# A change to a kernel

A Trainium2 kernel in Tile for eight cores. Each change is traced through the code before it is run; then its result is given, and at the end why.

## The inputs

From the reference program:

~~~python
kernel_name = 'mk_cond_seq_d2_seqx_r2_06de17'
~~~

The reference program's inputs, by name, type and shape, before any split over the cores:

~~~text
x: bfloat16 [8, 512, 512]
cond_2048: bfloat16 [8, 1024]
mask_BxSx1_fk1: bfloat16 [8, 512, 1]
L0_cond_ln_w: bfloat16 [512]
L0_cond_ln_b: bfloat16 [512]
L0_cond_Wq: bfloat16 [512, 512]
L0_cond_bq: bfloat16 [512]
L0_cond_Wk: bfloat16 [512, 512]
L0_cond_bk: bfloat16 [512]
L0_cond_Wv: bfloat16 [512, 512]
L0_cond_bv: bfloat16 [512]
L0_cond_W_emb: bfloat16 [1024, 1024]
L0_cond_b_emb: bfloat16 [1024]
L0_cond_ln2_w: bfloat16 [512]
L0_cond_ln2_b: bfloat16 [512]
L0_cond_W_out: bfloat16 [512, 512]
L0_cond_b_out: bfloat16 [512]
L1_cond_ln_g: bfloat16 [512]
L1_cond_ln_b: bfloat16 [512]
L1_cond_ada_w: bfloat16 [1536, 1024]
L1_cond_ada_b: bfloat16 [1536]
L1_cond_in_proj_w: bfloat16 [2048, 512]
L1_cond_conv_w: bfloat16 [1024, 4]
L1_cond_conv_b: bfloat16 [1024]
L1_cond_x_proj_w: bfloat16 [96, 1024]
L1_cond_dt_proj_w: bfloat16 [1024, 64]
L1_cond_dt_proj_b: bfloat16 [1024]
L1_cond_A_log: bfloat16 [1024, 16]
L1_cond_D_param: bfloat16 [1024]
L1_cond_out_proj_w: bfloat16 [512, 1024]
~~~

## The kernel

This version passes the check below.

~~~python
import concourse.bass as bass
import concourse.tile as tile
from concourse import mybir
from concourse.masks import make_identity
BF = mybir.dt.bfloat16
F32 = mybir.dt.float32
AF = mybir.ActivationFunctionType
ALU = mybir.AluOpType
AX = mybir.AxisListType
ET = mybir.EngineType
CORES = ("core_a", "core_b", "hbm")
EPS = 1e-5
N = 16
HALF = 256
NSPLIT = 3
REP = 48
NDA = 6
SET_EXP = "natural_log_exp_and_others"
def input_shard_spec():
    return {
        "x": (CORES, None, None),
        "cond_2048": (CORES, None),
        "mask_BxSx1_fk1": (CORES, None, None),
    }
def kernel(tc: tile.TileContext, ins: dict, outs: list) -> None:
    nc = tc.nc
    engines = {ET.Activation, ET.PE, ET.DVE, ET.Pool, ET.SP}
    with (
        tc.sbuf_pool(name="keep", bufs=1) as keep,
        tc.tile_pool(name="dr", bufs=1, space=bass.MemoryType.DRAM) as dr,
        tc.psum_pool(name="ps0", bufs=1) as ps0,
    ):
        with tc.sbuf_pool(name="early", bufs=1) as early, tc.psum_pool(name="ps", bufs=8) as ps:
            with tc.manual_schedule(engines=engines):
                env = front(tc, nc, ins, keep, early, ps, ps0, dr)
        with (
            tc.sbuf_pool(name="late", bufs=1, reuse_waits="tile") as late,
            tc.psum_pool(name="ps2", bufs=1, reuse_waits="tile") as ps2,
        ):
            with tc.manual_schedule(engines=engines):
                back(tc, nc, outs[0], keep, late, ps2, ps0, dr, env)
class Env:
    pass
def front(tc, nc, ins, keep, early, ps, ps0, dr):
    V, S, G, PE, SY = nc.vector, nc.scalar, nc.gpsimd, nc.tensor, nc.sync
    def mm_tile(shape, dt=F32, name="mm"):
        return ps.tile(shape, dt, name=name, tag="mm", bufs=7)
    x_sb = early.tile([128, 4, 512], BF, name="x_sb")
    x_ap = ins["x"].rearrange("b (i p) d -> p (b i) d", p=128)
    for i in range(4):
        (SY if i % 2 == 0 else S).dma_start(out=x_sb[:, i, :], in_=x_ap[:, i, :])
    rows_a = early.tile([16, 128], BF, name="rows_a")
    def vec_rows(eng, dst, nm):
        eng.dma_start(out=dst, in_=ins[nm].rearrange("(r f) -> r f", f=128))
    def row(nm, name, eng, lo=0, hi=512):
        t = early.tile([1, hi - lo], BF, name=name)
        eng.dma_start(out=t[:], in_=ins[nm][lo:hi].rearrange("(o f) -> o f", o=1))
        return t
    def load_w(nm, eng, kt, f):
        t = early.tile([128, kt, f], BF, name="w_" + nm)
        eng.dma_start(out=t[:], in_=ins[nm].rearrange("(k p) f -> p k f", p=128))
        return t
    vec_rows(SY, rows_a[0:4, :], "L0_cond_ln_w")
    vec_rows(S, rows_a[4:8, :], "L0_cond_ln_b")
    S.preload_act_table_set(SET_EXP)
    SY.dma_start(out=rows_a[8:16, :], in_=ins["cond_2048"].rearrange("b (r f) -> (b r) f", f=128))
    wk = load_w("L0_cond_Wk", SY, 4, 512)
    kv_rows = early.tile([2, 512], BF, name="kv_rows")
    kb_rows = early.tile([2, 512], BF, name="kb_rows")
    warm = early.tile([128, 512], BF, name="warm")
    V.memset(warm[:], 0.0)
    V.memset(kv_rows[:], 1.0)
    V.memset(kb_rows[:], 1.0)
    mrow = early.tile([1, 512], BF, name="mrow")
    mcol_bf = early.tile([128, 4], BF, name="mcol_bf")
    G.dma_start(out=mrow[:], in_=ins["mask_BxSx1_fk1"].rearrange("b t o -> (b o) t"))
    G.dma_start(out=kb_rows[1:2, :], in_=ins["L0_cond_bk"].rearrange("(o f) -> o f", o=1))
    G.dma_start(out=mcol_bf[:], in_=ins["mask_BxSx1_fk1"].rearrange("b (i p) o -> p (b i o)", p=128))
    wv = load_w("L0_cond_Wv", SY, 4, 512)
    bvB = early.tile([128, 512], BF, name="bvB")
    SY.dma_start(out=bvB[:], in_=ins["L0_cond_bv"][0:512].partition_broadcast(128))
    wq = load_w("L0_cond_Wq", SY, 4, 512)
    convw = early.tile([128, 8, 4], BF, name="convw")
    SY.dma_start(out=convw[:], in_=ins["L1_cond_conv_w"].rearrange("(e p) j -> p e j", p=128))
    bq_row = row("L0_cond_bq", "bq_row", SY)
    row_specs = [("L0_cond_b_emb", 8), ("L0_cond_ln2_w", 4), ("L0_cond_ln2_b", 4), ("L1_cond_ln_g", 4),
                 ("L1_cond_ln_b", 4), ("L1_cond_ada_b", 12), ("L1_cond_conv_b", 8), ("L1_cond_D_param", 8)]
    nb = sum(r for _, r in row_specs)
    rows_b = early.tile([nb, 128], BF, name="rows_b")
    off_b, o = {}, 0
    for nm, r in row_specs:
        off_b[nm] = (o, o + r)
        o += r
    for nm, _ in row_specs:
        vec_rows(SY, rows_b[off_b[nm][0]:off_b[nm][1], :], nm)
    wemb = load_w("L0_cond_W_emb", SY, 8, 1024)
    bo_row = row("L0_cond_b_out", "bo_row", SY)
    wout0 = load_w("L0_cond_W_out", SY, 4, 512)
    alog = early.tile([128, 8, N], BF, name="alog")
    SY.dma_start(out=alog[:], in_=ins["L1_cond_A_log"].rearrange("(e p) n -> p e n", p=128))
    dtw_n = early.tile([128, 8, 64], BF, name="dtw_n")
    SY.dma_start(out=dtw_n[:], in_=ins["L1_cond_dt_proj_w"].rearrange("(e p) r -> p e r", p=128))
    dtwT = keep.tile([97, 1024], BF, name="dtwT")
    V.memset(dtwT[64:96, :], 0.0)
    SY.dma_start(out=dtwT[96:97, :], in_=ins["L1_cond_dt_proj_b"].rearrange("(o f) -> o f", o=1))
    gate_row = early.tile([1, 512], BF, name="gate_row")
    SY.dma_start(out=gate_row[:], in_=ins["L1_cond_ada_b"][1024:1536].rearrange("(o f) -> o f", o=1))
    adaT = early.tile([128, 8, 1024], BF, name="adaT")
    adaG = early.tile([128, 8, 512], BF, name="adaG")
    SY.dma_start_transpose(out=adaT[:], in_=ins["L1_cond_ada_w"][0:1024, :])
    SY.dma_start_transpose(out=adaG[:], in_=ins["L1_cond_ada_w"][1024:1536, :])
    winT = keep.tile([128, 4, 2048], BF, name="winT")
    SY.dma_start_transpose(out=winT[:, :, 0:1024], in_=ins["L1_cond_in_proj_w"][0:1024, :])
    xpT = keep.tile([128, 8, 96], BF, name="xpT")
    SY.dma_start_transpose(out=xpT[:], in_=ins["L1_cond_x_proj_w"][:, :])
    SY.dma_start_transpose(out=winT[:, :, 1024:2048], in_=ins["L1_cond_in_proj_w"][1024:2048, :])
    ident = keep.tile([128, 128], BF, name="ident")
    make_identity(nc, ident[:])
    nhalf = keep.tile([128, 4], F32, name="nhalf")
    V.memset(nhalf[:], -0.5)
    eps_c = keep.tile([128, 1], F32, name="eps_c")
    V.memset(eps_c[:], EPS)
    ones_row = early.tile([1, 128], BF, name="ones_row")
    V.memset(ones_row[:], 1.0)
    ind2 = early.tile([128, 2], BF, name="ind2")
    V.memset(ind2[:], 0.0)
    V.memset(ind2[0:64, 0:1], 1.0)
    V.memset(ind2[64:128, 1:2], 1.0)
    att_bd = early.tile([128, 4, 128], BF, name="att_bd")
    G.memset(att_bd[:], 0.0)
    mcol = early.tile([128, 4], F32, name="mcol")
    G.tensor_copy(out=mcol[:], in_=mcol_bf[:])
    G.tensor_scalar(out=kv_rows[0:1, :], in0=mrow[:], scalar1=-1.0, scalar2=1.0e6, op0=ALU.add, op1=ALU.mult)
    xin = keep.tile([128, 8, 515], BF, name="xin")
    G.memset(xin[:, :, 0:3], 0.0)
    xd = keep.tile([97, 512], BF, name="xd")
    G.memset(xd[96:97, :], 1.0)
    pw = ps0.tile([128, 512], F32, name="pw", tag="acc", bufs=1)
    def fill(n):
        for _ in range(n):
            PE.matmul(pw[:], lhsT=warm[:, 0:128], rhs=warm[:], start=True, stop=True)
    fill(10)
    def stats(src, name):
        st = early.tile([128, 6], F32, name=name + "_st", tag="st", bufs=4)
        V.bn_stats(out=st[:], in_=src)
        mv = early.tile([128, 2], F32, name=name + "_mv", tag="mv", bufs=8)
        V.bn_aggr(out=mv[:], in_=st[:])
        return mv
    def rstd_act(mv, name):
        r = early.tile([128, 1], F32, name=name + "_r", tag="rstd", bufs=8)
        S.activation(out=r[:], in_=mv[:, 1:2], func=AF.Ln, bias=eps_c[:])
        S.activation(out=r[:], in_=r[:], func=AF.Exp, scale=-0.5)
        return r
    def rstd_pool(mv, name):
        r = early.tile([128, 1], F32, name=name + "_r", tag="rstd", bufs=8)
        V.tensor_scalar_add(out=mv[:, 1:2], in0=mv[:, 1:2], scalar1=EPS)
        G.tensor_tensor(out=r[:], in0=mv[:, 1:2], in1=nhalf[:, 0:1], op=ALU.pow)
        return r
    def hat(dst, src, mv, r):
        V.tensor_scalar(out=dst, in0=src, scalar1=mv[:, 0:1], scalar2=r[:], op0=ALU.subtract, op1=ALU.mult)
    xhat = early.tile([128, 4, 512], BF, name="xhat", tag="t2")
    xnT = early.tile([128, 4, 512], BF, name="xnT")
    pend = []
    for i in range(4):
        mv = stats(x_sb[:, i, :], f"ln1_{i}")
        pend.append((mv, rstd_act(mv, f"ln1_{i}")))
        if i >= 1:
            hat(xhat[:, i - 1, :], x_sb[:, i - 1, :], *pend[i - 1])
    hat(xhat[:, 3, :], x_sb[:, 3, :], *pend[3])
    pa = mm_tile([128, 16], BF, name="pa")
    PE.transpose(out=pa[:], in_=rows_a[:], identity=ident[0:16, 0:16])
    cols_a = keep.tile([128, 16], F32, name="cols_a")
    S.copy(out=cols_a[:], in_=pa[:])
    pts = [mm_tile([128, 512], BF, name="pt") for k in range(4)]
    for i in range(4):
        for k in range(4):
            PE.transpose(out=pts[k][:, i * 128:(i + 1) * 128], in_=xhat[:, i, k * 128:(k + 1) * 128], identity=ident[:])
        fill(3 if i < 3 else 4)
    for k in range(4):
        if k % 2 == 0:
            S.activation(out=xnT[:, k, :], in_=pts[k][:], func=AF.Identity, scale=cols_a[:, k:k + 1], bias=cols_a[:, 4 + k:5 + k])
        else:
            V.tensor_scalar(out=xnT[:, k, :], in0=pts[k][:], scalar1=cols_a[:, k:k + 1], scalar2=cols_a[:, 4 + k:5 + k],
                            op0=ALU.mult, op1=ALU.add)
    cnd = cols_a[:, 8:16]
    sg = keep.tile([128, 8], F32, name="sg")
    S.activation(out=sg[:], in_=cnd, func=AF.Exp, scale=-1.0)
    V.tensor_scalar_add(out=sg[:], in0=sg[:], scalar1=1.0)
    V.reciprocal(out=sg[:], in_=sg[:])
    sc_bf = keep.tile([128, 8], BF, name="sc_bf")
    V.tensor_tensor(out=sc_bf[:], in0=cnd, in1=sg[:], op=ALU.mult)
    dw = keep.tile([128, 8, 4, 128], BF, name="dw")
    dD = keep.tile([128, 8, 128], BF, name="dD")
    def conv_diag(e):
        G.tensor_tensor(out=dw[:, e], in0=ident[:].unsqueeze(1).to_broadcast([128, 4, 128]),
                        in1=convw[:, e, :].unsqueeze(2).to_broadcast([128, 4, 128]), op=ALU.mult)
    ek = early.tile([128, 4, 512], BF, name="ek", tag="t1")
    ksum = keep.tile([128, 4], F32, name="ksum")
    for j in range(4):
        pk = mm_tile([128, 512], name="pk")
        for k in range(4):
            PE.matmul(pk[:], lhsT=wk[:, k, j * 128:(j + 1) * 128], rhs=xnT[:, k, :], start=(k == 0), stop=False)
        PE.matmul(pk[:], lhsT=kb_rows[:, j * 128:(j + 1) * 128], rhs=kv_rows[:], start=False, stop=True)
        nm = early.tile([128, 1], F32, name="nm", tag="nm", bufs=4)
        V.tensor_reduce(out=nm[:], in_=pk[:], axis=AX.X, op=ALU.max, negate=True)
        S.activation(out=ek[:, j, :], in_=pk[:], func=AF.Exp, bias=nm[:], accum_out=ksum[:, j:j + 1])
    sc_rep = early.tile([128, 8, 128], BF, name="sc_rep")
    v_sb = early.tile([128, 4, 512], BF, name="v_sb")
    def values(i):
        pv = mm_tile([128, 512], name="pv")
        for k in range(4):
            PE.matmul(pv[:], lhsT=xnT[:, k, i * 128:(i + 1) * 128], rhs=wv[:, k, :], start=(k == 0), stop=(k == 3))
        V.tensor_tensor(out=v_sb[:, i, :], in0=pv[:], in1=bvB[:], op=ALU.add)
    ekT = early.tile([128, 4, 512], BF, name="ekT")
    def keys_t(i):
        pt = mm_tile([128, 512], BF, name="pt")
        for j in range(4):
            PE.transpose(out=pt[:, j * 128:(j + 1) * 128], in_=ek[:, j, i * 128:(i + 1) * 128], identity=ident[:])
        S.activation(out=ekT[:, i, :], in_=pt[:], func=AF.Copy, scale=mcol[:, i:i + 1])
    eq = early.tile([128, 4, 512], BF, name="eq", tag="t3")
    eqT = early.tile([128, 4, 512], BF, name="eqT")
    def queries(i):
        pq = mm_tile([128, 512], name="pq")
        for k in range(4):
            PE.matmul(pq[:], lhsT=xnT[:, k, i * 128:(i + 1) * 128], rhs=wq[:, k, :], start=(k == 0), stop=False)
        PE.matmul(pq[:], lhsT=ones_row[:], rhs=bq_row[:], start=False, stop=True)
        qm = early.tile([128, 8], F32, name="qm", tag="qm", bufs=2)
        pq3 = pq[:].rearrange("p (h d) -> p h d", d=64)
        V.tensor_reduce(out=qm[:], in_=pq3, axis=AX.X, op=ALU.max)
        qs = early.tile([128, 8, 64], F32, name="qs", tag="f32tmp", bufs=4)
        V.tensor_tensor(out=qs[:], in0=pq3, in1=qm[:].unsqueeze(2).to_broadcast([128, 8, 64]), op=ALU.subtract)
        S.activation(out=eq[:, i, :], in_=qs[:].rearrange("p h d -> p (h d)"), func=AF.Exp)
    rqs = {}
    def query_sums(hf):
        p = mm_tile([128, 2, 8], name="pqs")
        for q in range(2):
            i = 2 * hf + q
            for j in range(4):
                PE.matmul(p[:, q, 2 * j:2 * j + 2], lhsT=eqT[:, j, i * 128:(i + 1) * 128], rhs=ind2[:], start=True, stop=True)
        rq = early.tile([128, 2, 8], F32, name="rq", tag="rq", bufs=2)
        V.reciprocal(out=rq[:], in_=p[:])
        rqs[hf] = rq
    def queries_t(i):
        pt = mm_tile([128, 512], BF, name="pt")
        for j in range(4):
            PE.transpose(out=pt[:, j * 128:(j + 1) * 128], in_=eq[:, i, j * 128:(j + 1) * 128], identity=ident[:])
        S.copy(out=eqT[:, :, i * 128:(i + 1) * 128], in_=pt[:].rearrange("p (j t) -> p j t", j=4))
    for e in range(6):
        conv_diag(e)
    G.tensor_copy(out=sc_rep[:], in_=sc_bf[:].unsqueeze(2).to_broadcast([128, 8, 128]))
    for e in range(6, 8):
        conv_diag(e)
    values(0)
    queries(0)
    for i in range(4):
        keys_t(i)
    values(1)
    queries(1)
    values(2)
    queries_t(0)
    queries(2)
    values(3)
    queries_t(1)
    queries(3)
    queries_t(2)
    rk = keep.tile([128, 4], F32, name="rk")
    V.reciprocal(out=rk[:], in_=ksum[:])
    patt = mm_tile([128, 4, 128], name="patt")
    for j in range(4):
        for i in range(4):
            PE.matmul(patt[:, j, :], lhsT=ekT[:, i, j * 128:(j + 1) * 128], rhs=v_sb[:, i, j * 128:(j + 1) * 128],
                      start=(i == 0), stop=(i == 3))
    for lo in (0, 64):
        V.tensor_tensor(out=att_bd[lo:lo + 64, :, lo:lo + 64], in0=patt[lo:lo + 64, :, lo:lo + 64],
                        in1=rk[lo:lo + 64, :].unsqueeze(2).to_broadcast([64, 4, 64]), op=ALU.mult)
    queries_t(3)
    query_sums(0)
    pb = mm_tile([128, nb], BF, name="pb")
    PE.transpose(out=pb[:], in_=rows_b[:], identity=ident[0:nb, 0:nb])
    cols_b = keep.tile([128, nb], F32, name="cols_b")
    S.copy(out=cols_b[:], in_=pb[:])
    def colb(nm, a=0, b=None):
        lo, hi = off_b[nm]
        return cols_b[:, lo + a:(hi if b is None else lo + b)]
    def g_add1(ap):
        G.tensor_scalar(out=ap, in0=ap, scalar1=1.0, scalar2=1.0, op0=ALU.add, op1=ALU.mult)
    def cond_product(w, name):
        p = mm_tile([128, 8, REP], name=name)
        for m in range(8):
            for k in range(8):
                PE.matmul(p[:, m, :], lhsT=w[:, k, m * 128:(m + 1) * 128], rhs=sc_rep[:, k, 0:REP],
                          start=(k == 0), stop=(k == 7))
        return p[:, :, 0]
    pe_ = cond_product(wemb, "pe_")
    emb = keep.tile([128, 8], F32, name="emb")
    s2 = keep.tile([128, 4], F32, name="s2")
    b2 = keep.tile([128, 4], F32, name="b2")
    V.tensor_tensor(out=emb[:], in0=pe_, in1=colb("L0_cond_b_emb"), op=ALU.add)
    g_add1(emb[:, 0:4])
    G.tensor_tensor(out=s2[:], in0=emb[:, 0:4], in1=colb("L0_cond_ln2_w"), op=ALU.mult)
    G.tensor_tensor(out=b2[:], in0=emb[:, 0:4], in1=colb("L0_cond_ln2_b"), op=ALU.mult)
    G.tensor_tensor(out=b2[:], in0=b2[:], in1=emb[:, 4:8], op=ALU.add)
    yhat = early.tile([128, 4, 512], BF, name="yhat", tag="t2")
    yns = {}
    def attend(i, rstd):
        py = mm_tile([128, 512], name="py")
        for j in range(4):
            PE.matmul(py[:, j * 128:(j + 1) * 128], lhsT=eqT[:, j, i * 128:(i + 1) * 128], rhs=att_bd[:, j, :],
                      start=True, stop=True)
        y = early.tile([128, 512], BF, name="y", tag="y", bufs=2)
        V.tensor_tensor(out=y[:].rearrange("p (h d) -> p h d", d=64), in0=py[:].rearrange("p (h d) -> p h d", d=64),
                        in1=rqs[i // 2][:, i % 2, :].unsqueeze(2).to_broadcast([128, 8, 64]), op=ALU.mult)
        mv = stats(y[:], f"ln2_{i}")
        yns[i] = (y[:], mv, rstd(mv, f"ln2_{i}"))
    Aneg = keep.tile([128, 8, N], F32, name="Aneg")
    S.activation(out=Aneg[:], in_=alog[:], func=AF.Exp)
    attend(0, rstd_act)
    attend(1, rstd_act)
    query_sums(1)
    S.preload_act_table_set("silu_and_others")
    hat(yhat[:, 0, :], *yns[0])
    hat(yhat[:, 1, :], *yns[1])
    pad = cond_product(adaT, "pad")
    x1 = keep.tile([128, 4, 512], F32, name="x1")
    x1h = early.tile([128, 4, 512], BF, name="x1h", tag="t1")
    hT = early.tile([128, 4, 512], BF, name="hT", tag="t3")
    xn3T = keep.tile([128, 4, 512], BF, name="xn3T")
    pos, x1s = {}, {}
    def resid_start(i):
        pos[i] = mm_tile([128, 512], name="po")
        PE.matmul(pos[i][:], lhsT=ident[:], rhs=x_sb[:, i, :], start=True, stop=False)
        PE.matmul(pos[i][:], lhsT=ones_row[:], rhs=bo_row[:], start=False, stop=False)
    def hidden(hf):
        pt = mm_tile([128, 4, HALF], BF, name="pt")
        for k in range(4):
            for q in range(2):
                i = 2 * hf + q
                PE.transpose(out=pt[:, k, q * 128:(q + 1) * 128], in_=yhat[:, i, k * 128:(k + 1) * 128], identity=ident[:])
        for k in range(4):
            S.activation(out=hT[:, k, hf * HALF:(hf + 1) * HALF], in_=pt[:, k, :], func=AF.Silu,
                         scale=s2[:, k:k + 1], bias=b2[:, k:k + 1])
    def resid(i, now=True):
        po = pos[i]
        for k in range(4):
            PE.matmul(po[:], lhsT=hT[:, k, i * 128:(i + 1) * 128], rhs=wout0[:, k, :], start=False, stop=(k == 3))
        if now:
            resid_stats(i)
    def resid_stats(i):
        po = pos[i]
        mv = stats(po[:], f"ln3_{i}")
        x1s[i] = (mv, rstd_pool(mv, f"ln3_{i}"))
    def x1hat(i, eng):
        mv, r = x1s[i]
        if eng is V:
            hat(x1h[:, i, :], pos[i][:], mv, r)
        else:
            nmr = early.tile([128, 1], F32, name="nmr", tag="nmr", bufs=2)
            G.tensor_scalar(out=nmr[:], in0=mv[:, 0:1], scalar1=r[:], scalar2=-1.0, op0=ALU.mult, op1=ALU.mult)
            S.activation(out=x1h[:, i, :], in_=pos[i][:], func=AF.Identity, scale=r[:], bias=nmr[:])
    def keep_x1(i):
        S.copy(out=x1[:, i, :], in_=pos[i][:])
    s3 = keep.tile([128, 4], F32, name="s3")
    b3 = keep.tile([128, 4], F32, name="b3")
    def modulate(hf):
        pt = [mm_tile([128, 2, HALF], BF, name="pt") for _ in range(2)]
        for k in range(4):
            for q in range(2):
                i = 2 * hf + q
                PE.transpose(out=pt[k % 2][:, k // 2, q * 128:(q + 1) * 128], in_=x1h[:, i, k * 128:(k + 1) * 128], identity=ident[:])
        return pt
    def modulate_evac(hf, pt, both):
        tsl = slice(hf * HALF, (hf + 1) * HALF)
        for k in range(4):
            if both and k % 2 == 0:
                S.activation(out=xn3T[:, k, tsl], in_=pt[k % 2][:, k // 2, :], func=AF.Identity, scale=s3[:, k:k + 1], bias=b3[:, k:k + 1])
            else:
                V.tensor_scalar(out=xn3T[:, k, tsl], in0=pt[k % 2][:, k // 2, :], scalar1=s3[:, k:k + 1], scalar2=b3[:, k:k + 1],
                                op0=ALU.mult, op1=ALU.add)
    gate = keep.tile([128, 512], BF, name="gate")
    def make_gate():
        pg = ps0.tile([128, 512], F32, name="pg", tag="acc", bufs=1)
        for k in range(8):
            PE.matmul(pg[:], lhsT=sc_rep[:, k, :], rhs=adaG[:, k, :], start=(k == 0), stop=False)
        PE.matmul(pg[:], lhsT=ones_row[:], rhs=gate_row[:], start=False, stop=True)
        return lambda: S.copy(out=gate[:], in_=pg[:])
    hidden(0)
    G.tensor_tensor(out=dD[:], in0=ident[:].unsqueeze(1).to_broadcast([128, 8, 128]),
                    in1=colb("L1_cond_D_param").unsqueeze(2).to_broadcast([128, 8, 128]), op=ALU.mult)
    attend(2, rstd_pool)
    attend(3, rstd_pool)
    resid_start(0)
    resid_start(1)
    hat(yhat[:, 2, :], *yns[2])
    hat(yhat[:, 3, :], *yns[3])
    ada = keep.tile([128, 8], F32, name="ada")
    V.tensor_tensor(out=ada[:], in0=pad, in1=colb("L1_cond_ada_b", 0, 8), op=ALU.add)
    g_add1(ada[:, 4:8])
    G.tensor_tensor(out=s3[:], in0=ada[:, 4:8], in1=colb("L1_cond_ln_g"), op=ALU.mult)
    G.tensor_tensor(out=b3[:], in0=ada[:, 4:8], in1=colb("L1_cond_ln_b"), op=ALU.mult)
    G.tensor_tensor(out=b3[:], in0=b3[:], in1=ada[:, 0:4], op=ALU.add)
    resid(0)
    resid(1)
    hidden(1)
    resid_start(2)
    resid_start(3)
    pdw = mm_tile([64, 1024], BF, name="pdw")
    for e in range(8):
        PE.transpose(out=pdw[:, e * 128:(e + 1) * 128], in_=dtw_n[:, e, :], identity=ident[:])
    x1hat(0, V)
    x1hat(1, V)
    S.copy(out=dtwT[0:64, :], in_=pdw[:])
    pm = modulate(0)
    modulate_evac(0, pm, True)
    resid(2)
    resid(3, False)
    u = keep.tile([128, 8, 512], BF, name="u")
    sz = keep.tile([128, 8, 512], BF, name="sz")
    B_t = keep.tile([128, 4, N], BF, name="B_t")
    def in_proj(alloc, e2, hf, eng):
        t0 = hf * HALF
        pi = alloc([128, 2, HALF], name="pi")
        for q in range(2):
            e = 2 * e2 + q
            for k in range(4):
                PE.matmul(pi[:, q, :], lhsT=winT[:, k, e * 128:(e + 1) * 128], rhs=xn3T[:, k, t0:t0 + HALF],
                          start=(k == 0), stop=(k == 3))
        dst = xin[:, 2 * e2:2 * e2 + 2, 3 + t0:3 + t0 + HALF]
        if eng is V:
            return [("V", lambda: V.tensor_copy(out=dst, in_=pi[:]))]
        return [("S", lambda: S.copy(out=dst, in_=pi[:]))]
    def conv(alloc, e2, hf, func):
        t0 = hf * HALF
        pc = alloc([128, 2, HALF], name="pc")
        for q in range(2):
            e = 2 * e2 + q
            for j in range(4):
                PE.matmul(pc[:, q, :], lhsT=dw[:, e, j, :], rhs=xin[:, e, t0 + j:t0 + j + HALF],
                          start=(j == 0), stop=(j == 3))
        return [("S", lambda e=2 * e2 + q, q=q: S.activation(
            out=u[:, e, t0:t0 + HALF], in_=pc[:, q, :], func=func, bias=colb("L1_cond_conv_b", e, e + 1))) for q in range(2)]
    def z_proj(alloc, e2, hf, func):
        t0 = hf * HALF
        pz = alloc([128, 2, HALF], name="pz")
        for q in range(2):
            e = 2 * e2 + q
            for k in range(4):
                PE.matmul(pz[:, q, :], lhsT=winT[:, k, 1024 + e * 128:1024 + (e + 1) * 128], rhs=xn3T[:, k, t0:t0 + HALF],
                          start=(k == 0), stop=(k == 3))
        return [("S", lambda: S.activation(out=sz[:, 2 * e2:2 * e2 + 2, t0:t0 + HALF], in_=pz[:], func=func))]
    def x_proj(alloc, hf):
        t0 = hf * HALF
        px = alloc([96, HALF], name="px")
        for e in range(8):
            PE.matmul(px[:], lhsT=xpT[:, e, :], rhs=u[:, e, t0:t0 + HALF], start=(e == 0), stop=(e == 7))
        return [("V", lambda: V.tensor_copy(out=xd[0:96, t0:t0 + HALF], in_=px[:]))]
    def b_cols(alloc, hf):
        pB = alloc([128, 2, 32], BF, name="pB")
        for q in range(2):
            tb = 2 * hf + q
            PE.transpose(out=pB[:, q, :], in_=xd[64:96, tb * 128:(tb + 1) * 128], identity=ident[64:96, 64:96])
        return [("V", lambda: V.tensor_copy(out=B_t[:, 2 * hf:2 * hf + 2, :], in_=pB[:, :, 0:16]))]
    def run(fs):
        for _, f in fs:
            f()
    run(in_proj(mm_tile, 0, 0, V))
    run(in_proj(mm_tile, 1, 0, S))
    resid_stats(3)
    x1hat(2, V)
    x1hat(3, S)
    G.tensor_scalar(out=Aneg[:], in0=Aneg[:], scalar1=-1.0, scalar2=1.0, op0=ALU.mult, op1=ALU.mult)
    run(conv(mm_tile, 0, 0, AF.Silu))
    keep_x1(0)
    run(in_proj(mm_tile, 2, 0, V))
    run(conv(mm_tile, 1, 0, AF.Silu))
    keep_x1(1)
    run(in_proj(mm_tile, 3, 0, V))
    run(conv(mm_tile, 2, 0, AF.Silu))
    run(conv(mm_tile, 3, 0, AF.Silu))
    keep_x1(2)
    keep_x1(3)
    run(z_proj(mm_tile, 0, 0, AF.Silu))
    run(x_proj(mm_tile, 0))
    dt_sb = keep.tile([128, 8, 512], F32, name="dt_sb")
    def dt_proj(alloc, e2, hf):
        t0 = hf * HALF
        pd = alloc([128, 2, HALF], name="pd")
        for q in range(2):
            e = 2 * e2 + q
            PE.matmul(pd[:, q, :], lhsT=dtwT[:, e * 128:(e + 1) * 128], rhs=xd[:, t0:t0 + HALF], start=True, stop=True)
        return [("S", lambda: S.activation(out=dt_sb[:, 2 * e2:2 * e2 + 2, t0:t0 + HALF], in_=pd[:], func=AF.Softplus))]
    env = Env()
    env.__dict__.update({k: v for k, v in locals().items() if k != "env"})
    env.cscr = [dr.tile([N, HALF], BF, name=f"cscr{hf}") for hf in range(2)]
    SY.dma_start(out=env.cscr[0][:], in_=xd[80:96, 0:HALF])
    run(b_cols(mm_tile, 0))
    pm = modulate(1)
    S.preload_act_table_set("softplus")
    for e2 in range(4):
        run(dt_proj(mm_tile, e2, 0))
    S.preload_act_table_set(SET_EXP)
    modulate_evac(1, pm, False)
    env.gate_evac = make_gate()
    return env
def back(tc, nc, out, keep, late, ps, ps0, dr, env):
    V, S, G, PE, SY = nc.vector, nc.scalar, nc.gpsimd, nc.tensor, nc.sync
    ident, xd, B_t, Aneg, dt_sb, u, sz, dD, gate, x1 = (
        getattr(env, k) for k in ("ident", "xd", "B_t", "Aneg", "dt_sb", "u", "sz", "dD", "gate", "x1"))
    def mm_tile(shape, dt=F32, name="mm"):
        return ps.tile(shape, dt, name=name, tag="mm", bufs=2)
    def acc_tile(shape, dt=F32, name="acc"):
        return ps0.tile(shape, dt, name=name, tag="acc", bufs=1)
    turn = [0]
    def any_tile(shape, dt=F32, name="any"):
        turn[0] += 1
        return (acc_tile if turn[0] % 2 else mm_tile)(shape, dt, name=name)
    dB = late.tile([128, 4, N, 128], BF, name="dB")
    Cb = late.tile([128, N, 512], BF, name="Cb")
    dA_bufs = [late.tile([128, 1024], F32, name=f"dA{r}") for r in range(NDA)]
    yz = late.tile([128, 8, 512], BF, name="yz")
    hl = late.tile([128, 8, N], BF, name="hl")
    cw = late.tile([128, 8, N], BF, name="cw")
    ex0 = late.tile([128, 8, N], F32, name="ex0")
    mine = late.tile([128, 4, 512], BF, name="mine")
    every = [late.tile([128, 8, 512], BF, name=f"every{g}")[:] for g in range(2)]
    every.insert(0, env.winT[:].rearrange("p k f -> p (k f)").rearrange("p (r f) -> p r f", r=8))
    E0 = 8 - NSPLIT
    woT = late.tile([128, 8, 512], BF, name="woT")
    def clear_first(b):
        G.memset(b[:].rearrange("p (n t) -> p n t", t=HALF)[:, :, 0:1], 0.0)
    def load_c(hf):
        t0 = hf * HALF
        for h in range(2):
            SY.dma_start(out=Cb[:, 8 * h:8 * h + 8, t0:t0 + HALF], in_=env.cscr[hf][8 * h:8 * h + 8, :].partition_broadcast(128))
    def diag_b(eng, tb, g):
        eng.tensor_tensor(out=dB[:, tb, 4 * g:4 * g + 4, :], in0=ident[:].unsqueeze(1).to_broadcast([128, 4, 128]),
                          in1=B_t[:, tb, 4 * g:4 * g + 4].unsqueeze(2).to_broadcast([128, 4, 128]), op=ALU.mult)
    dtuT = {}
    dtus = {}
    def make_dtu(eng, gi):
        e, t0, tl = groups[gi]
        dtu = late.tile([128, HALF], BF, name="dtu", tag="dtu", bufs=4)
        eng.tensor_tensor(out=dtu[:, 0:tl], in0=dt_sb[:, e, t0:t0 + tl], in1=u[:, e, t0:t0 + tl], op=ALU.mult)
        dtus[gi] = dtu
    def prep(gi, eng):
        e, t0, tl = groups[gi]
        dtu = dtus.pop(gi)
        ptu = mm_tile([128, HALF], BF, name="ptu")
        for q in range(tl // 128):
            PE.transpose(out=ptu[:, q * 128:(q + 1) * 128], in_=dtu[:, q * 128:(q + 1) * 128], identity=ident[:])
        t = late.tile([128, 2, 128], BF, name="dtuT", tag="dtuT", bufs=4)
        dst, src = t[:, 0:tl // 128, :], ptu[:, 0:tl].rearrange("p (a b) -> p a b", b=128)
        if eng is V:
            V.tensor_copy(out=dst, in_=src)
        else:
            S.copy(out=dst, in_=src)
        dtuT[e, t0] = t
    def carry(lo, hi):
        G.tensor_tensor(out=cw[:, lo:hi, :], in0=ex0[:, lo:hi, :], in1=hl[:, lo:hi, :], op=ALU.mult)
    def start_decay(t0):
        V.tensor_tensor(out=ex0[:], in0=Aneg[:], in1=dt_sb[:, :, t0:t0 + 1].to_broadcast([128, 8, N]), op=ALU.mult)
        S.activation(out=ex0[:], in_=ex0[:], func=AF.Exp)
    groups = [(e, 0, HALF) for e in range(8)]
    groups += [(e, HALF, HALF if e < E0 else 128) for e in range(8)]
    groups += [(e, HALF + 128, 128) for e in range(E0, 8)]
    pieces, first_piece, last_piece = [], {}, {}
    for gi, (e, t0, tl) in enumerate(groups):
        nn = 1024 // tl
        first_piece[gi] = len(pieces)
        for n0 in range(0, N, nn):
            pieces.append((gi, e, t0, tl, n0, nn))
        last_piece[gi] = len(pieces) - 1
    K = len(pieces)
    k_b = first_piece[8]
    first_small = first_piece[8 + E0]
    pbbs, hcs, pys, hs = {}, {}, {}, {}
    def prep_at(gi):
        return first_piece[gi] - 6
    def exps(k):
        gi, e, t0, tl, n0, nn = pieces[k]
        da = dA_bufs[k % NDA][:].rearrange("p (n t) -> p n t", t=tl)
        if first_small <= k < first_small + NDA:
            G.memset(da[:, :, 0:1], 0.0)
        for q in range(nn):
            S.activation(out=da[:, q, 1:tl], in_=dt_sb[:, e, t0 + 1:t0 + tl], func=AF.Exp, scale=Aneg[:, e, n0 + q:n0 + q + 1])
    def bmm(k):
        gi, e, t0, tl, n0, nn = pieces[k]
        pbb = ps.tile([128, 1024], F32, name="pbb", tag="big", bufs=2)
        pbbs[k] = pbb
        pb3 = pbb[:].rearrange("p (n t) -> p n t", t=tl)
        carry = t0 > 0
        nq = nn // 2
        tb0 = t0 // 128
        for g in range(2):
            ns = slice(g * nq, (g + 1) * nq)
            for b in reversed(range(tl // 128)):
                PE.matmul(pb3[:, ns, b * 128:(b + 1) * 128], lhsT=dtuT[e, t0][:, b, :],
                          rhs=dB[:, tb0 + b, n0 + g * nq:n0 + (g + 1) * nq, :], start=True, stop=not (carry and b == 0))
            if carry:
                PE.matmul(pb3[:, ns, 0], lhsT=ident[:], rhs=cw[:, e, n0 + g * nq:n0 + (g + 1) * nq], start=False, stop=True)
    def scan(k):
        gi, e, t0, tl, n0, nn = pieces[k]
        h = late.tile([128, 1024], BF, name="h", tag="h", bufs=6)
        V.tensor_tensor_scan(out=h[:], data0=dA_bufs[k % NDA][:], data1=pbbs.pop(k)[:], initial=0.0, op0=ALU.mult, op1=ALU.add)
        h3 = h[:].rearrange("p (n t) -> p n t", t=tl)
        hc = late.tile([128, 1024], BF, name="hc", tag="hc", bufs=4)
        hcs[k] = hc[:].rearrange("p (n t) -> p n t", t=tl)
        (V if k == K - 1 else G).tensor_tensor(out=hcs[k], in0=h3, in1=Cb[:, n0:n0 + nn, t0:t0 + tl], op=ALU.mult)
        hs[k] = h3
    def save_state(k):
        gi, e, t0, tl, n0, nn = pieces[k]
        h3 = hs.pop(k)
        if t0 + tl < 512:
            S.copy(out=hl[:, e, n0:n0 + nn], in_=h3[:, :, tl - 1])
    def ysum(k):
        gi, e, t0, tl, n0, nn = pieces[k]
        if k == first_piece[gi]:
            pys[gi] = ps.tile([128, HALF], F32, name="py", tag="py", bufs=1)
            PE.matmul(pys[gi][:, 0:tl], lhsT=dD[:, e, :], rhs=u[:, e, t0:t0 + tl], start=True, stop=False)
        py = pys[gi][:, 0:tl]
        hc = hcs.pop(k)
        for q in range(nn):
            PE.matmul(py, lhsT=ident[:], rhs=hc[:, q, :], start=False, stop=(k == last_piece[gi] and q == nn - 1))
    def gated(gi):
        e, t0, tl = groups[gi]
        V.tensor_tensor(out=yz[:, e, t0:t0 + tl], in0=pys[gi][:, 0:tl], in1=sz[:, e, t0:t0 + tl], op=ALU.mult)
    accs = {}
    def project(i, es, alloc=acc_tile):
        if i not in accs:
            accs[i] = alloc([128, 512], name="po2")
        for e in es:
            PE.matmul(accs[i][:], lhsT=yz[:, e, i * 128:(i + 1) * 128], rhs=woT[:, e, :], start=(e == 0), stop=(e == 7))
    def finish(i):
        V.tensor_tensor(out=mine[:, i, :], in0=accs.pop(i)[:], in1=x1[:, i, :], op=ALU.add)
    def gather(g, lo, nt):
        with tc.collective(replica_groups=[list(range(8))], shared_outs=[every[g]], sems=1) as cc:
            (recv,) = cc.sems
            cc.remote_dma_broadcast_einops(every[g], mine[:, lo:lo + nt, :].rearrange("p i d -> p (i d)"),
                                           remote_sem=recv, repeat="R p f -> S p R f")
            cc.wait_inc(recv, 16, acquire=[every[g]])
        for r in range(8):
            SY.dma_start(out=out[r, lo * 128:(lo + nt) * 128, :].rearrange("(i p) d -> p i d", p=128),
                         in_=every[g][:, r, :].rearrange("p (i d) -> p i d", d=512))
    def act_silu(parts, first=True, last=None):
        def f():
            if first:
                S.preload_act_table_set("silu_and_others")
            for ap in parts:
                S.activation(out=ap, in_=ap, func=AF.Silu)
            if last:
                S.preload_act_table_set(last)
        return f
    def dt_a():
        return [("S", lambda: S.preload_act_table_set("softplus"))] + [x for e2 in range(3) for x in env.dt_proj(acc_tile if e2 == 2 else mm_tile, e2, 1)]
    def dt_b():
        return [("A", f) for _, f in env.dt_proj(mm_tile, 3, 1)] + [("A", lambda: S.preload_act_table_set(SET_EXP))]
    def x_rest():
        SY.dma_start(out=env.cscr[1][:], in_=xd[80:96, HALF:512])
        load_c(1)
        return env.b_cols(mm_tile, 1)
    pe_work, act_work = {}, {}
    seq = [lambda: env.in_proj(any_tile, 0, 1, V), lambda: env.in_proj(any_tile, 1, 1, V),
           lambda: env.in_proj(any_tile, 2, 1, V), lambda: env.conv(any_tile, 0, 1, AF.Identity),
           lambda: env.in_proj(any_tile, 3, 1, V), lambda: env.conv(any_tile, 1, 1, AF.Identity),
           lambda: env.conv(any_tile, 2, 1, AF.Identity), lambda: env.conv(any_tile, 3, 1, AF.Identity),
           lambda: env.z_proj(any_tile, 1, 0, AF.Copy),
           lambda: env.z_proj(any_tile, 2, 0, AF.Copy), lambda: env.z_proj(any_tile, 3, 0, AF.Copy)]
    for i, f in enumerate(seq):
        pe_work[i] = f
    KS = len(seq) + 1
    act_work[KS] = [act_silu([sz[:, 2:8, 0:HALF], u[:, :, HALF:512]], last=SET_EXP)]
    pe_work[KS + 3] = lambda: env.x_proj(mm_tile, 1)
    pe_work[KS + 6] = dt_a
    pe_work[KS + 7] = lambda: dt_b() + x_rest()
    for i in range(4):
        pe_work[KS + 9 + i] = lambda i=i: env.z_proj(any_tile, i, 1, AF.Copy)
    act_work[k_b] = [act_silu([sz[:, :, HALF:512]], last=SET_EXP)]
    dve_work, pool_work = {}, {}
    for g in range(4):
        for q in range(2):
            (pool_work if q else dve_work).setdefault(KS + 10 + 2 * g, []).append(
                lambda g=g, q=q: diag_b(G if q else V, 2 + q, g))
    dve_work.setdefault(KS + 17, []).append(lambda: V.tensor_tensor(
        out=woT[:], in0=woT[:], in1=gate[:].unsqueeze(1).to_broadcast([128, 8, 512]), op=ALU.mult))
    act_work.setdefault(KS + 10, []).append(lambda: start_decay(HALF))
    pool_work.setdefault(k_b - 4, []).append(lambda: carry(0, 6))
    pool_work.setdefault(k_b + 6, []).append(lambda: carry(6, 8))
    act_work.setdefault(last_piece[15] - 3, []).append(lambda: start_decay(HALF + 128))
    for e in range(E0, 8):
        pool_work.setdefault(last_piece[e + 8] + 2, []).append(lambda e=e: carry(e, e + 1))
    due = {last_piece[gi] + 2: gi for gi in range(len(groups))}
    after = {}
    def at(k, *fs):
        after.setdefault(k, []).extend(fs)
    last = last_piece
    for i in range(2):
        at(last[7] + 3 + 3 * i, lambda i=i: project(i, range(0, 4)))
        at(last[7] + 4 + 3 * i, lambda i=i: project(i, range(4, 8)))
        at(last[7] + 5 + 3 * i, lambda i=i: finish(i))
    at(last[7] + 9, lambda: gather(0, 0, 2))
    at(last[12] + 3, lambda: project(2, range(0, E0)))
    for e in range(E0, 8):
        at(last[8 + e] + 2, lambda e=e: project(2, [e]))
    at(last[15] + 3, lambda: finish(2), lambda: gather(1, 2, 1))
    at(last[15] + 2, lambda: project(3, range(0, E0), mm_tile))
    for j, e in enumerate(range(E0, 7)):
        at(last[16 + j] + 2, lambda e=e: project(3, [e]))
    load_c(0)
    SY.dma_start_transpose(out=woT[:], in_=env.ins["L1_cond_out_proj_w"][:, :])
    for b in dA_bufs[0:3]:
        clear_first(b)
    for g in range(2, 4):
        for tb in range(2):
            diag_b(G, tb, g)
    for b in dA_bufs[3:]:
        clear_first(b)
    for tb in range(2):
        diag_b(V, tb, 0)
    make_dtu(V, 0)
    prep(0, V)
    for tb in range(2):
        diag_b(V, tb, 1)
    AH = NDA - 1
    for k in range(AH):
        exps(k)
        if k == 0:
            env.gate_evac()
    bmm(0)
    evac_act, evac = [], []
    for k in range(K + 3):
        for gi in range(1, len(groups)):
            if max(0, first_piece[gi] - 10) == k and gi:
                make_dtu(G, gi)
            if prep_at(gi) == k:
                prep(gi, S)
        if k + 1 < K:
            bmm(k + 1)
        if k == 1:
            prep(1, S)
        if 0 <= k - 2 < K:
            ysum(k - 2)
        if k + AH < K:
            exps(k + AH)
        if 0 <= k - 1 < K:
            save_state(k - 1)
        for f in evac_act:
            f()
        old, evac = evac, (pe_work[k]() if k in pe_work else [])
        evac_act = [f for eng, f in evac if eng == "S"]
        for eng, f in evac:
            if eng == "A":
                f()
        for f in act_work.get(k, []) + pool_work.get(k, []):
            f()
        if k < K:
            scan(k)
        for eng, f in old:
            if eng == "V":
                f()
        for f in dve_work.get(k, []):
            f()
        if k in due:
            gated(due[k])
        for f in after.get(k, []):
            f()
    project(3, [7])
    finish(3)
    gather(2, 3, 1)
~~~

## The check

Each version is built for the chip and then run in the instruction-level simulator with its race detector on. The run must end, and the outputs must be finite and agree with the reference within bounds. A version can fail by a data race, a semaphore race, a deadlock, NaN or inf, wrong values, a read of memory that it has not written, or a refusal by the build. The simulator fills memory that was never written with NaN and refuses most reads of bytes that still belong to an earlier tile. Tile gives a tile its slot at its first write; tiles of one tag take their slots in the order in which the code first writes them, while other ready work may be reordered; a deadlock over slots is found when the kernel is built.

## Change 1, to the kernel above

~~~diff
--- before.py
+++ after.py
@@ -205,7 +205,7 @@
         V.tensor_reduce(out=nm[:], in_=pk[:], axis=AX.X, op=ALU.max, negate=True)
         S.activation(out=ek[:, j, :], in_=pk[:], func=AF.Exp, bias=nm[:], accum_out=ksum[:, j:j + 1])
     sc_rep = early.tile([128, 8, 128], BF, name="sc_rep")
-    v_sb = early.tile([128, 4, 512], BF, name="v_sb")
+    v_sb = early.tile([128, 4, 512], BF, name="v_sb", tag="t4")
     def values(i):
         pv = mm_tile([128, 512], name="pv")
         for k in range(4):
@@ -217,13 +217,15 @@
         for j in range(4):
             PE.transpose(out=pt[:, j * 128:(j + 1) * 128], in_=ek[:, j, i * 128:(i + 1) * 128], identity=ident[:])
         S.activation(out=ekT[:, i, :], in_=pt[:], func=AF.Copy, scale=mcol[:, i:i + 1])
-    eq = early.tile([128, 4, 512], BF, name="eq", tag="t3")
+    eq = early.tile([128, 4, 512], BF, name="eq")
     eqT = early.tile([128, 4, 512], BF, name="eqT")
     def queries(i):
         pq = mm_tile([128, 512], name="pq")
         for k in range(4):
             PE.matmul(pq[:], lhsT=xnT[:, k, i * 128:(i + 1) * 128], rhs=wq[:, k, :], start=(k == 0), stop=False)
         PE.matmul(pq[:], lhsT=ones_row[:], rhs=bq_row[:], start=False, stop=True)
+        return pq
+    def query_exp(i, pq):
         qm = early.tile([128, 8], F32, name="qm", tag="qm", bufs=2)
         pq3 = pq[:].rearrange("p (h d) -> p h d", d=64)
         V.tensor_reduce(out=qm[:], in_=pq3, axis=AX.X, op=ALU.max)
@@ -250,35 +252,6 @@
     G.tensor_copy(out=sc_rep[:], in_=sc_bf[:].unsqueeze(2).to_broadcast([128, 8, 128]))
     for e in range(6, 8):
         conv_diag(e)
-    values(0)
-    queries(0)
-    for i in range(4):
-        keys_t(i)
-    values(1)
-    queries(1)
-    values(2)
-    queries_t(0)
-    queries(2)
-    values(3)
-    queries_t(1)
-    queries(3)
-    queries_t(2)
-    rk = keep.tile([128, 4], F32, name="rk")
-    V.reciprocal(out=rk[:], in_=ksum[:])
-    patt = mm_tile([128, 4, 128], name="patt")
-    for j in range(4):
-        for i in range(4):
-            PE.matmul(patt[:, j, :], lhsT=ekT[:, i, j * 128:(j + 1) * 128], rhs=v_sb[:, i, j * 128:(j + 1) * 128],
-                      start=(i == 0), stop=(i == 3))
-    for lo in (0, 64):
-        V.tensor_tensor(out=att_bd[lo:lo + 64, :, lo:lo + 64], in0=patt[lo:lo + 64, :, lo:lo + 64],
-                        in1=rk[lo:lo + 64, :].unsqueeze(2).to_broadcast([64, 4, 64]), op=ALU.mult)
-    queries_t(3)
-    query_sums(0)
-    pb = mm_tile([128, nb], BF, name="pb")
-    PE.transpose(out=pb[:], in_=rows_b[:], identity=ident[0:nb, 0:nb])
-    cols_b = keep.tile([128, nb], F32, name="cols_b")
-    S.copy(out=cols_b[:], in_=pb[:])
     def colb(nm, a=0, b=None):
         lo, hi = off_b[nm]
         return cols_b[:, lo + a:(hi if b is None else lo + b)]
@@ -291,18 +264,9 @@
                 PE.matmul(p[:, m, :], lhsT=w[:, k, m * 128:(m + 1) * 128], rhs=sc_rep[:, k, 0:REP],
                           start=(k == 0), stop=(k == 7))
         return p[:, :, 0]
-    pe_ = cond_product(wemb, "pe_")
-    emb = keep.tile([128, 8], F32, name="emb")
-    s2 = keep.tile([128, 4], F32, name="s2")
-    b2 = keep.tile([128, 4], F32, name="b2")
-    V.tensor_tensor(out=emb[:], in0=pe_, in1=colb("L0_cond_b_emb"), op=ALU.add)
-    g_add1(emb[:, 0:4])
-    G.tensor_tensor(out=s2[:], in0=emb[:, 0:4], in1=colb("L0_cond_ln2_w"), op=ALU.mult)
-    G.tensor_tensor(out=b2[:], in0=emb[:, 0:4], in1=colb("L0_cond_ln2_b"), op=ALU.mult)
-    G.tensor_tensor(out=b2[:], in0=b2[:], in1=emb[:, 4:8], op=ALU.add)
     yhat = early.tile([128, 4, 512], BF, name="yhat", tag="t2")
     yns = {}
-    def attend(i, rstd):
+    def attend(i, rstd, late=None):
         py = mm_tile([128, 512], name="py")
         for j in range(4):
             PE.matmul(py[:, j * 128:(j + 1) * 128], lhsT=eqT[:, j, i * 128:(i + 1) * 128], rhs=att_bd[:, j, :],
@@ -310,20 +274,18 @@
         y = early.tile([128, 512], BF, name="y", tag="y", bufs=2)
         V.tensor_tensor(out=y[:].rearrange("p (h d) -> p h d", d=64), in0=py[:].rearrange("p (h d) -> p h d", d=64),
                         in1=rqs[i // 2][:, i % 2, :].unsqueeze(2).to_broadcast([128, 8, 64]), op=ALU.mult)
-        mv = stats(y[:], f"ln2_{i}")
-        yns[i] = (y[:], mv, rstd(mv, f"ln2_{i}"))
-    Aneg = keep.tile([128, 8, N], F32, name="Aneg")
-    S.activation(out=Aneg[:], in_=alog[:], func=AF.Exp)
-    attend(0, rstd_act)
-    attend(1, rstd_act)
-    query_sums(1)
-    S.preload_act_table_set("silu_and_others")
-    hat(yhat[:, 0, :], *yns[0])
-    hat(yhat[:, 1, :], *yns[1])
-    pad = cond_product(adaT, "pad")
+        ys[i] = y
+        if late is None:
+            ystats(i)
+    ys = {}
+    def ystats(i):
+        mv = stats(ys[i][:], f"ln2_{i}")
+        yns[i] = (ys[i][:], mv, rstd_pool(mv, f"ln2_{i}"))
+    s2 = keep.tile([128, 4], F32, name="s2")
+    b2 = keep.tile([128, 4], F32, name="b2")
     x1 = keep.tile([128, 4, 512], F32, name="x1")
     x1h = early.tile([128, 4, 512], BF, name="x1h", tag="t1")
-    hT = early.tile([128, 4, 512], BF, name="hT", tag="t3")
+    hT = early.tile([128, 4, 512], BF, name="hT", tag="t4")
     xn3T = keep.tile([128, 4, 512], BF, name="xn3T")
     pos, x1s = {}, {}
     def resid_start(i):
@@ -383,36 +345,6 @@
             PE.matmul(pg[:], lhsT=sc_rep[:, k, :], rhs=adaG[:, k, :], start=(k == 0), stop=False)
         PE.matmul(pg[:], lhsT=ones_row[:], rhs=gate_row[:], start=False, stop=True)
         return lambda: S.copy(out=gate[:], in_=pg[:])
-    hidden(0)
-    G.tensor_tensor(out=dD[:], in0=ident[:].unsqueeze(1).to_broadcast([128, 8, 128]),
-                    in1=colb("L1_cond_D_param").unsqueeze(2).to_broadcast([128, 8, 128]), op=ALU.mult)
-    attend(2, rstd_pool)
-    attend(3, rstd_pool)
-    resid_start(0)
-    resid_start(1)
-    hat(yhat[:, 2, :], *yns[2])
-    hat(yhat[:, 3, :], *yns[3])
-    ada = keep.tile([128, 8], F32, name="ada")
-    V.tensor_tensor(out=ada[:], in0=pad, in1=colb("L1_cond_ada_b", 0, 8), op=ALU.add)
-    g_add1(ada[:, 4:8])
-    G.tensor_tensor(out=s3[:], in0=ada[:, 4:8], in1=colb("L1_cond_ln_g"), op=ALU.mult)
-    G.tensor_tensor(out=b3[:], in0=ada[:, 4:8], in1=colb("L1_cond_ln_b"), op=ALU.mult)
-    G.tensor_tensor(out=b3[:], in0=b3[:], in1=ada[:, 0:4], op=ALU.add)
-    resid(0)
-    resid(1)
-    hidden(1)
-    resid_start(2)
-    resid_start(3)
-    pdw = mm_tile([64, 1024], BF, name="pdw")
-    for e in range(8):
-        PE.transpose(out=pdw[:, e * 128:(e + 1) * 128], in_=dtw_n[:, e, :], identity=ident[:])
-    x1hat(0, V)
-    x1hat(1, V)
-    S.copy(out=dtwT[0:64, :], in_=pdw[:])
-    pm = modulate(0)
-    modulate_evac(0, pm, True)
-    resid(2)
-    resid(3, False)
     u = keep.tile([128, 8, 512], BF, name="u")
     sz = keep.tile([128, 8, 512], BF, name="sz")
     B_t = keep.tile([128, 4, N], BF, name="B_t")
@@ -462,24 +394,103 @@
     def run(fs):
         for _, f in fs:
             f()
+    values(0)
+    query_exp(0, queries(0))
+    for i in range(4):
+        keys_t(i)
+    values(1)
+    query_exp(1, queries(1))
+    values(2)
+    queries_t(0)
+    values(3)
+    queries_t(1)
+    rk = keep.tile([128, 4], F32, name="rk")
+    V.reciprocal(out=rk[:], in_=ksum[:])
+    patt = mm_tile([128, 4, 128], name="patt")
+    for j in range(4):
+        for i in range(4):
+            PE.matmul(patt[:, j, :], lhsT=ekT[:, i, j * 128:(j + 1) * 128], rhs=v_sb[:, i, j * 128:(j + 1) * 128],
+                      start=(i == 0), stop=(i == 3))
+    query_sums(0)
+    pb = mm_tile([128, nb], BF, name="pb")
+    PE.transpose(out=pb[:], in_=rows_b[:], identity=ident[0:nb, 0:nb])
+    cols_b = keep.tile([128, nb], F32, name="cols_b")
+    S.copy(out=cols_b[:], in_=pb[:])
+    pq2 = queries(2)
+    for lo in (0, 64):
+        V.tensor_tensor(out=att_bd[lo:lo + 64, :, lo:lo + 64], in0=patt[lo:lo + 64, :, lo:lo + 64],
+                        in1=rk[lo:lo + 64, :].unsqueeze(2).to_broadcast([64, 4, 64]), op=ALU.mult)
+    Aneg = keep.tile([128, 8, N], F32, name="Aneg")
+    S.activation(out=Aneg[:], in_=alog[:], func=AF.Exp)
+    S.preload_act_table_set("silu_and_others")
+    attend(0, rstd_pool)
+    attend(1, rstd_pool)
+    pe_ = cond_product(wemb, "pe_")
+    pq3 = queries(3)
+    hat(yhat[:, 0, :], *yns[0])
+    emb = keep.tile([128, 8], F32, name="emb")
+    V.tensor_tensor(out=emb[:], in0=pe_, in1=colb("L0_cond_b_emb"), op=ALU.add)
+    hat(yhat[:, 1, :], *yns[1])
+    g_add1(emb[:, 0:4])
+    G.tensor_tensor(out=s2[:], in0=emb[:, 0:4], in1=colb("L0_cond_ln2_w"), op=ALU.mult)
+    G.tensor_tensor(out=b2[:], in0=emb[:, 0:4], in1=colb("L0_cond_ln2_b"), op=ALU.mult)
+    G.tensor_tensor(out=b2[:], in0=b2[:], in1=emb[:, 4:8], op=ALU.add)
+    G.tensor_tensor(out=dD[:], in0=ident[:].unsqueeze(1).to_broadcast([128, 8, 128]),
+                    in1=colb("L1_cond_D_param").unsqueeze(2).to_broadcast([128, 8, 128]), op=ALU.mult)
+    hidden(0)
+    S.preload_act_table_set(SET_EXP)
+    query_exp(2, pq2)
+    query_exp(3, pq3)
+    resid_start(0)
+    resid_start(1)
+    pad = cond_product(adaT, "pad")
+    ada = keep.tile([128, 8], F32, name="ada")
+    V.tensor_tensor(out=ada[:], in0=pad, in1=colb("L1_cond_ada_b", 0, 8), op=ALU.add)
+    g_add1(ada[:, 4:8])
+    G.tensor_tensor(out=s3[:], in0=ada[:, 4:8], in1=colb("L1_cond_ln_g"), op=ALU.mult)
+    G.tensor_tensor(out=b3[:], in0=ada[:, 4:8], in1=colb("L1_cond_ln_b"), op=ALU.mult)
+    G.tensor_tensor(out=b3[:], in0=b3[:], in1=ada[:, 0:4], op=ALU.add)
+    resid(0)
+    resid(1)
+    queries_t(2)
+    queries_t(3)
+    S.preload_act_table_set("silu_and_others")
+    query_sums(1)
+    pdw = mm_tile([64, 1024], BF, name="pdw")
+    for e in range(8):
+        PE.transpose(out=pdw[:, e * 128:(e + 1) * 128], in_=dtw_n[:, e, :], identity=ident[:])
+    x1hat(0, V)
+    x1hat(1, V)
+    pm = modulate(0)
+    attend(2, rstd_pool, V)
+    modulate_evac(0, pm, True)
+    S.copy(out=dtwT[0:64, :], in_=pdw[:])
+    ystats(2)
+    attend(3, rstd_pool, V)
+    resid_start(2)
     run(in_proj(mm_tile, 0, 0, V))
+    ystats(3)
+    hat(yhat[:, 2, :], *yns[2])
     run(in_proj(mm_tile, 1, 0, S))
-    resid_stats(3)
-    x1hat(2, V)
-    x1hat(3, S)
-    G.tensor_scalar(out=Aneg[:], in0=Aneg[:], scalar1=-1.0, scalar2=1.0, op0=ALU.mult, op1=ALU.mult)
     run(conv(mm_tile, 0, 0, AF.Silu))
+    hat(yhat[:, 3, :], *yns[3])
     keep_x1(0)
     run(in_proj(mm_tile, 2, 0, V))
+    hidden(1)
+    keep_x1(1)
     run(conv(mm_tile, 1, 0, AF.Silu))
-    keep_x1(1)
+    resid_start(3)
     run(in_proj(mm_tile, 3, 0, V))
+    resid(2)
     run(conv(mm_tile, 2, 0, AF.Silu))
+    resid(3)
+    x1hat(2, V)
     run(conv(mm_tile, 3, 0, AF.Silu))
+    x1hat(3, V)
+    run(z_proj(mm_tile, 0, 0, AF.Silu))
+    run(x_proj(mm_tile, 0))
     keep_x1(2)
     keep_x1(3)
-    run(z_proj(mm_tile, 0, 0, AF.Silu))
-    run(x_proj(mm_tile, 0))
     dt_sb = keep.tile([128, 8, 512], F32, name="dt_sb")
     def dt_proj(alloc, e2, hf):
         t0 = hf * HALF
~~~

### Trace

1. The hunks, in the diff's order.
 - `v_sb` moves to tag `t4`.
 - `eq` leaves tag `t3` for its own tag. `queries` now returns `pq`, and the DVE/ACT part becomes `query_exp(i, pq)`.
 - The block from `values(0)` to the copy into `cols_b` is deleted here and comes back later. It touches the `mm` PSUM slots, `rk`, `att_bd`, `cols_b`.
 - The `pe_`/`emb`/`s2`/`b2` block is deleted here. `attend` gains `late`.
 - `ystats` and `ys` are added. The `Aneg`, `attend(0)`, `attend(1)`, `pad` block is deleted here. `hT` moves to `t4`.
 - The block from `hidden(0)` to `resid(3, False)` is deleted here.
 - The last hunk adds the whole new order after `run`, and removes or moves `resid_stats(3)`, `x1hat`, `keep_x1`, and a `G.tensor_scalar` on `Aneg`.

2. SBUF tags. Is space or a tag lifetime broken? Before, `t3` held `eq` and `hT` (4 KiB per partition) and `v_sb` had 4 KiB. Now `t4` holds `v_sb` and `hT`, and `eq` has 4 KiB. The sum is unchanged. `v_sb` is last read by the `patt` matmuls, and `hT` is first written in `hidden(0)`, which is written much later. `x1h` (`t1`) is first written at `x1hat(0, V)`, after every `keys_t` has read `ek`. `yhat` (`t2`) follows the last read of `xhat`. This closes.

3. PSUM tag `mm`, 7 slots, in the written order. Can an eighth tile be needed while seven are live? The counts are:
 - After `queries_t(1)`: `patt`, then the short `pqs` and `pb`, then `pq2`. `patt` ends at the `att_bd` writes.
 - `attend(0)` and `attend(1)`: `pq2` plus one `py` each.
 - `pe_`, then `pq3 = queries(3)`: `pq2`, `pe_`, `pq3`, three live. `pe_` ends at the `emb` addition.
 - `hidden(0)`: `pq2`, `pq3`, `pt`. Both `query_exp` calls then end the two query tiles.
 - `resid_start(0)`, `resid_start(1)`, `pad`: three. `pad` ends at `ada`.
 - `queries_t(2)`, `queries_t(3)`, `query_sums(1)`: one short tile above the two residuals.
 - `pdw`, then two `pm` tiles: five. `attend(2, rstd_pool, V)` adds `py`: six. `modulate_evac(0, pm, True)` and the `dtwT` copy bring it back to two.
 - `attend(3)`, `pos[2]`, `in_proj`: at most four. `keep_x1(0)` and `keep_x1(1)` free two before `resid_start(3)`.
 - The tail holds `pos[2]`, `pos[3]` and one or two short tiles until `keep_x1(3)`.
 The peak is six, and `acc` is separate. No wait on slots closes a cycle.

4. Tile sizes and accumulation. `pe_` is 8 x 48 x 4 = 1536 bytes and `pdw` is 1024 x 2 = 2048 bytes, each within one bank. The residual groups `pos[i]` stay open for a long time while others start. The Trainium skill's PSUM page says a starting matmul clears written bits over its own bank and quadrants, so another group's start in a different bank leaves `pos[i]` intact. Each live tile has its own bank. This closes.

5. Names and first reads. `colb` is now defined before `cols_b`, but it is called only after `S.copy(out=cols_b[:], in_=pb[:])`; the first use is the `emb` addition. `ys = {}` is bound before `attend` is called. `pq3` inside `query_exp` is local to it, so it does not clash with the outer `pq3`. `rqs[0]` is filled by `query_sums(0)` before `attend(0)`; that call reads `eqT` columns for i = 0 and 1, written by `queries_t(0)` and `queries_t(1)`. `rqs[1]` is filled after `queries_t(2)` and `queries_t(3)`, before `attend(2)`. `att_bd` is complete before `attend(0)`.

6. Small rotating tags. `y` has two buffers: `y0` and `y1` are read by `hat(yhat[:, 0, :]...)` and `hat(yhat[:, 1, :]...)` before `attend(2)` writes. `y2` and `y3` then take them. `qm` and `rq` have two buffers and at most two live tiles at a time. `mv` and `rstd` have eight and never hold more than a few live tiles. Nothing remains open.

7. Residual order. `resid_start(2)` precedes `hidden(1)`, `resid_start(3)` precedes `resid(3)`, and `resid(3)` now runs its statistics itself, so the removed `resid_stats(3)` is made up. `x1hat(2, V)` and `x1hat(3, V)` precede `modulate(1)`. `s3` and `b3` are written before `modulate_evac(0, ...)`. `xn3T` for half 0 is written before `in_proj(mm_tile, 0, 0, V)`.

8. Activation tables. `Aneg` uses Exp under `SET_EXP`, then silu is loaded, then `hidden(0)`, then `SET_EXP` again for `query_exp(2, pq2)` and `query_exp(3, pq3)`, then silu before `hidden(1)` and the convolutions. The new ln2 statistics use `rstd_pool`, with no Exp or Ln. The sets match the functions.

9. The `Aneg` lines. Who makes it negative? The old code had `S.activation(out=Aneg[:], in_=alog[:], func=AF.Exp)` and, after `x1hat(3, S)`,
 `G.tensor_scalar(out=Aneg[:], in0=Aneg[:], scalar1=-1.0, scalar2=1.0, op0=ALU.mult, op1=ALU.mult)`.
 The new order contains the Exp. The diff's last hunk removes the `G.tensor_scalar`. Among the added lines, the place after `x1hat(2, V)` and `x1hat(3, V)` goes straight to `run(z_proj(...))` and `x_proj`, and no other added line writes `Aneg`. The unchanged end of `front` does not write it either.

10. Is the sign restored in `back`? `exps` uses `scale=Aneg[:, e, n0 + q:n0 + q + 1]` on `dt_sb` with Exp, and `start_decay` multiplies `Aneg` by `dt_sb` and takes Exp. Neither has a minus. `dt_sb` is a Softplus and so positive. Each coefficient is therefore exp(+A dt) > 1 where it must be exp(-A dt) < 1. This is certain on every schedule.

11. What follows in the scan? For one group of 256 columns, a row starts at coefficient 0 and then multiplies 255 growing coefficients. With a dt near 0.69 (softplus of 0) and A = 1 the factor is 2 per step, near 2^255, beyond fp32 at about 2^128. With A = 16 a dt of 0.022 gives 0.35 x 255 = 90 in the exponent, past about 88. Overflow gives inf in `h`. In `ysum`, `ident` as stationary operand multiplies inf by 0 in other partitions and gives NaN. If both A and dt were small, the results would be finite but wrong; the input distributions are not printed.

12. Weighing. Slots, tags, tables and first reads close. The certain fault is the lost negation of `Aneg`: the recurrence grows exponentially. Overflow within 255 steps needs only a mean A times dt above about 0.35, so inf or NaN on the way is the likelier first sign, with finite wrong values as the alternative. The forecast is a failure by inf or NaN.

Verdict before the run: it produces NaN or inf (chance of passing: 2 in 100).

### Result

The version produced NaN or inf.

~~~text
concourse.bass_interp.WorkerFailure: Worker process crashed during simulation: 1 (exit code 1), 2 (exit code 1), 3 (exit code 1), 4 (exit code 1), 5 (exit code 1), 6 (exit code 1), 7 (exit code 1), 8 (exit code 1)
Worker 1 raised bass_rust.NonfiniteError: h_1097 has 6912 nan elements, 5.2734375%
(The other workers' errors are in this exception's `raised`, and on stderr.)
~~~

## Trying a fix

Steps 9 to 11 found this fault. The NaN sits in `h_1097`, the scan output of `[128, 1024]`: 6912 of 131072 elements is 5.2734375%. 6912 is 27 rows of 256, which fits a row's clearing coefficient 0 meeting inf. The deleted `G.tensor_scalar` on `Aneg` has to return.

~~~diff
--- before.py
+++ after.py
@@ -488,4 +488,5 @@
     run(conv(mm_tile, 3, 0, AF.Silu))
     x1hat(3, V)
+    G.tensor_scalar(out=Aneg[:], in0=Aneg[:], scalar1=-1.0, scalar2=1.0, op0=ALU.mult, op1=ALU.mult)
     run(z_proj(mm_tile, 0, 0, AF.Silu))
     run(x_proj(mm_tile, 0))
~~~

The restored line follows the Exp that writes `Aneg` and precedes every reader in `back`, so each coefficient is again exp(-A dt), at most 1, and the scan stays bounded. It takes no tile and no slot, and its operands are in SBUF. The remaining risk is a second fault of the new order that the NaN hid, in the statistics, the residuals or the late attention; the slot counts and first reads leave none visible. Chance of passing: 93 in 100.

The patched version passed the check.

The run confirms that the returned negation ends the NaN and that the reordered version then passes; the patched version was not run on a chip. The patch cures the fault, adds no order beyond the data's own and gives up no part of the change. "27 rows of 256" is one reading of 6912: it assumes a 256-column group, and 54 rows of 128 would fit as well. No other place needs mending.

## Why change 1 failed

The deciding rule comes from the code: `Aneg` is written by an Exp and so is positive, and its readers in `back` take it as already negative. Before the change one in-place line, after `x1hat(3, S)` in `front`, stood between that write and those readers. The write is in `front` and the readers are in `back`, so nothing near either shows that the line is missing.

A chip would be harmed too: the instructions executed are the same wrong recurrence, whose positive exponent stands in the code.

The trace in hindsight. The forecast was right, and for the right cause. Steps 9 and 10 decided it.

Step 11 is false in where NaN first arises: it has "inf in `h`" and then NaN from `ysum`, where "`ident` as stationary operand multiplies inf by 0". The message reports NaN in `h_1097` itself, the scan's output, before any `ysum` product of that tile.

Step 3 counts in the written order, and there its counts hold: `run` writes the evacuation of each `pi` or `pc` tile before the next tile.

The patched version passes with the order, slots and tags of the change, so the run bears out that these close. Step 11's input sizes were a guess; the failing result shows that the recurrence reaches NaN, which fits the overflow, but the message prints no inf.

To carry over. When a change moves whole blocks of a kernel, match each removed in-place update, such as a sign flip, with an added line that makes the same value after the write it updates and before the first read that needs it, or show that no reader needs it any longer.
